# A change to a kernel

A Trainium2 kernel in raw Bass. Each change is traced through the code before it is run; then its result is given, and at the end why.

## The inputs

The reference program's inputs, by name, type and shape:

~~~text
x: float32 [16, 128, 128]
ctx_1024: float32 [16, 128, 128]
L0_attn_Wq: float32 [128, 128]
L0_attn_bq: float32 [128]
L0_attn_Wk: float32 [128, 128]
L0_attn_bk: float32 [128]
L0_attn_Wv: float32 [128, 128]
L0_attn_bv: float32 [128]
L0_attn_Wo: float32 [128, 128]
L0_attn_bo: float32 [128]
L0_xattn_Wq: float32 [128, 128]
L0_xattn_Wk: float32 [128, 128]
L0_xattn_Wv: float32 [128, 128]
L0_xattn_bv: float32 [128]
L0_xattn_Wo: float32 [128, 128]
L0_xattn_bo: float32 [128]
L0_ffn_router_w1: float32 [128, 128]
L0_ffn_router_w2: float32 [128, 16]
L0_ffn_w1: float32 [16, 128, 256]
L0_ffn_w2: float32 [16, 128, 256]
L0_ffn_w3: float32 [16, 256, 128]
~~~

## The kernel

This version passes the check below. Parts that the changes do not touch are left out, as marked.

~~~python
import numpy as np
import concourse.bass as bass
from concourse import mybir
from contextlib import ExitStack
B, S, D = 16, 128, 128
H, HD = 16, 8
E, CAP, F = 16, 32, 256
HT = 4
NG = B // HT
MT = F // 128
EPS = 1e-5
SCALE = HD ** -0.5
MASKED = -1e30
RSQRT_MAGIC = 1597463007
NEWTON = 3
LOW_BITS = 12
C_ID, C_IOTA = 0, 128
C_END = C_IOTA + CAP
WQ, WK, WV, WO, XQ, XK, XV, XO, RW1 = range(9)
BV, BO, XBV, XBO = range(4)
def constants():
    c = np.zeros((128, C_END), np.float32)
    c[:, C_ID:C_ID + 128] = np.eye(128)
    p = np.arange(128)
    c[:, C_IOTA:C_IOTA + CAP] = np.arange(1, CAP + 1)
    own = np.zeros((128, HT), np.float32)
    own[p, (p // HD) % HT] = 1.0
    q, k = p[:, None], p[None, :]
    causal = np.where(k <= q, 0.0, MASKED)
    strict = np.where((k < q) | ((q == 0) & (k == 0)), 0.0, MASKED)
    return np.concatenate([c, own], 1), np.stack([np.eye(128), causal, strict], 1).astype(np.float32)
def decoder_kernel(nc, x, ctx_t, consts, masks, weights, bias_cols, bias_rows, rw2, expert_w, scratch, out):
    f32, f32r, bf16, i32 = mybir.dt.float32, mybir.dt.float32r, mybir.dt.bfloat16, mybir.dt.int32
    ALU, ACT, AX = mybir.AluOpType, mybir.ActivationFunctionType, mybir.AxisListType
    ctx = ExitStack()
    with ctx:
        def sb(name, shape, dt=f32):
            return ctx.enter_context(nc.sbuf_tensor(name, shape, dt))
        def ps(name, shape):
            return ctx.enter_context(nc.psum_tensor(name, shape, f32))
        def sem(name):
            return ctx.enter_context(nc.semaphore(name))
        resid = sb("resid", [128, B, 128])
        kv = sb("kv", [128, 4 * B * 128])
        q_parts = kv[:, 0:1024].rearrange("p (s t) -> p s t", s=2)
        k_parts = kv[:, 1024:2048].rearrange("p (s t) -> p s t", s=2)
# ... lines 47 to 53 left out
        maskf = sb("maskf", [128, 3, 128])
        ident = cst[:, C_ID:C_ID + 128]
        iota = cst[:, C_IOTA:C_IOTA + CAP]
        own = cst[:, C_END:C_END + HT]
        ident_b = sb("ident_b", [128, 128], bf16)
        mask_b = [sb(f"mask_b{i}", [128, HT, 128], bf16) for i in range(2)]
        wt = sb("wt", [128, 9, 128])
        wo_own = [sb(f"wo_own{i}", [128, HT, 128]) for i in range(2)]
        bcol = sb("bcol", [128, 2])
        bq_scaled = sb("bq_scaled", [128, 1])
        brow = sb("brow", [128, 4, 128])
        table_in = sb("table_in", [128, 1])
        table_out = sb("table_out", [128, 4])
        rw2p = sb("rw2p", [128, 32])
        keys_bd = [sb(f"keys_bd{r}", [128, 4, HT, 128], f32r) for r in range(2)]
        values = [sb(f"values{r}", [128, 128]) for r in range(2)]
        probs = [work[:, 4096 + 1024 * u:5120 + 1024 * u].rearrange("p (h k) -> p h k", h=8) for u in (0, 1)]
        probs_t = [work[:, 6144 + 512 * i:6656 + 512 * i] for i in range(4)]
        neg_max = [sb(f"neg_max{u}", [128, 8]) for u in range(2)]
        sums = [sb(f"sums{r}", [128, H]) for r in range(2)]
        rec_small = sb("rec_small", [128, H])
        rec = [sb(f"rec{r}", [128, HT, 4, 32]) for r in range(2)]
        rec_t = [sb(f"rec_t{r}", [128, HT, 128]) for r in range(2)]
        heads = [sb(f"heads{r}", [128, HT, 128]) for r in range(2)]
        bn6 = sb("bn6", [128, B, 6])
        mv = sb("mv", [128, B, 2])
        var = sb("var", [128, B])
        rs = sb("rs", [128, B])
        tmp = sb("tmp", [128, B])
        rsi = sb("rsi", [128, B], i32)
        normed4 = sb("normed4", [128, HT, 128])
        normed4_t = sb("normed4_t", [128, HT, 128])
        ctx4 = sb("ctx4", [128, HT, 128])
        lneg = sb("lneg", [128, NG])
        zsum = sb("zsum", [128, NG])
        top = sb("top", [128, NG, CAP])
        tsum = sb("tsum", [128, NG])
        ones = sb("ones", [128, NG, 128])
        def by_group(area, i):
            return area[:, 512 * i:512 * i + 512].rearrange("p (g t) -> p g t", g=NG)
        norm_t = [by_group(kv, g) for g in range(NG)]
        hid = [by_group(kv, NG + g) for g in range(NG)]
        probs_e, left, picked = [by_group(kv, 2 * NG + i) for i in range(3)]
        norm = work[:, 0:2048].rearrange("p (b d) -> p b d", b=B)
        place = [by_group(work, 4 + i) for i in range(2)]
        place_t = [by_group(work, 6 + i) for i in range(2)]
        sel = [sb(f"sel{r}", [128, E, CAP]) for r in range(3)]
        selw = [sb(f"selw{r}", [128, E, CAP]) for r in range(2)]
        scatter = late[:, :].rearrange("p (b m t) -> p b m t", b=B, m=4)
        exp_in = kv[:, :].rearrange("p (e b c) -> p e b c", e=E, b=B)
# ... lines 104 to 112 left out
        score_p = ps("score_p", [128, 4, HT, 128])
        turn_p = [ps(f"turn_p{i}", [128, HT, 128]) for i in range(2)]
        heads_p = ps("heads_p", [128, HT, 128])
        aux_p = ps("aux_p", [128, HT, 128])
        banks = [score_p[:, i] for i in range(4)] + [turn_p[0][:], turn_p[1][:], heads_p[:], aux_p[:]]
# ... lines 118 to 132 left out
        s_split = sem("s_split")
        s_q_written = sem("s_q_written")
        s_k_written = sem("s_k_written")
# ... lines 136 to 144 left out
        s_rec = sem("s_rec")
        s_rec_turned = sem("s_rec_turned")
        s_rec_copied = sem("s_rec_copied")
        s_turned = sem("s_turned")
        s_turn_copied = sem("s_turn_copied")
        s_turn3_copied = sem("s_turn3_copied")
        s_mixed = sem("s_mixed")
        s_heads = sem("s_heads")
        s_projected = sem("s_projected")
        s_added = sem("s_added")
        s_norm = sem("s_norm")
        s_norm_t = sem("s_norm_t")
        s_norm_tc = sem("s_norm_tc")
        s_hid = sem("s_hid")
        s_hid_s = sem("s_hid_s")
        s_logits = sem("s_logits")
        s_lmax = sem("s_lmax")
        s_lexp = sem("s_lexp")
        s_place = sem("s_place")
        s_place_t = sem("s_place_t")
# ... lines 165 to 171 left out
        s_w = [sem(f"s_w{r}") for r in range(4)]
        s_gate = sem("s_gate")
        s_value = sem("s_value")
        s_silu = sem("s_silu")
        s_act = sem("s_act")
        s_y = sem("s_y")
        s_yc = sem("s_yc")
        s_yd = [sem(f"s_yd{r}") for r in range(2)]
        s_comb = sem("s_comb")
        s_fin = sem("s_fin")
        s_out = sem("s_out")
        COMBINE_BANKS = (6, 7, 0, 1, 2, 3, 4, 5)
        STACKED = 16 * 4
        CONSTS = 16 * 6
        block = ctx.enter_context(nc.Block())
        JOBS = 2 * B
        PREPS = JOBS // HT
        def at_least(n, least):
            return not isinstance(n, int) or n >= least
        def steps(engine, step, slot):
            step(0)
            with engine.Fori(1, 3) as k:
                step(k, SELF)
            step(3)
            step(4)
            with engine.Fori(5, 7) as k:
                step(k, CROSS)
            step(7)
            slot(JOBS, 0, PREPS)
            slot(JOBS + 1, 1, PREPS)
        SELF, CROSS = 0, 1
        KEYS, QUERIES, VALUES, TURN = range(4)
        def kind_of(n, kind):
            return kind if not isinstance(n, int) else SELF if n < B else CROSS
        def has_next(k):
            return not isinstance(k, int) or k < PREPS - 1
        def next_kind(k, kind):
            return kind if not isinstance(k, int) else SELF if k + 1 < NG else CROSS
        def batches_of(q, kind):
            return (q if kind == SELF else q - NG) * HT
        def batches_ahead(k, kind):
            return (k + 2) % NG * HT if isinstance(k, int) else ((2 if kind == SELF else 6) - k) * (B - HT)
        def parity(k, kind):
            return k % 2 if isinstance(k, int) else k * -1 + (2 if kind == SELF else 6)
        def next_parity(k, kind):
            return (k + 1) % 2 if isinstance(k, int) else k - (1 if kind == SELF else 5)
        def newton(vector, engine, cols):
            v, y, w = var[:, cols], rs[:, cols], tmp[:, cols]
            for i in range(NEWTON):
                if i > 0:
                    engine.drain()
                vector.tensor_tensor(w, y, y, ALU.mult)
                engine.drain()
                vector.tensor_tensor(w, w, v, ALU.mult)
                engine.drain()
                vector.tensor_scalar(w, w, -0.5, 1.5, ALU.mult, ALU.add)
                engine.drain()
                last = vector.tensor_tensor(y, y, w, ALU.mult)
            return last
        @block.sync
        def _(sp):
            for g in range(NG):
                sp.dma_start(resid[:, HT * g:HT * g + HT, :],
                             x[HT * g:HT * g + HT].rearrange("b s d -> s b d")).then_inc(s_x[g], 16)
                if g == 0:
                    sp.dma_start(cst[:], consts).then_inc(s_const, 16)
                    sp.dma_start(wt[:], weights).then_inc(s_const, 16)
                    sp.dma_start(maskf[:], masks).then_inc(s_const, 16)
                    sp.dma_start(bcol[:], bias_cols).then_inc(s_const, 16)
                    sp.dma_start(brow[:], bias_rows).then_inc(s_const, 16)
            sp.wait_ge(s_pool_const, 1)
            sp.dma_start(rw2p[:, 0:E], rw2).then_inc(s_const, 16)
            sp.dma_start(ctx_all, ctx_t).then_inc(s_ctx, 16)
            def stack(q, r):
                sp.wait_ge(s_split, q * 2 + 1)
                sp.dma_start(scratch[KEYS], k_parts).then_inc(s_k_written, 16)
                if at_least(q, 2):
                    sp.wait_ge(s_keys, q * 4 - 4)
                sp.wait_ge(s_k_written, q * 16 + 16)
                for s in range(4):
                    sp.dma_start(k_stack[32 * s:32 * s + 32, r].rearrange("p g b t -> p g (b t)"),
                                 scratch[KEYS, :, (0, 1, 0, 1)[s], :].rearrange("(g p) t -> p g t", g=4)).then_inc(s_k_stack, 16)
                sp.wait_ge(s_split, q * 2 + 2)
                sp.dma_start(scratch[QUERIES], q_parts).then_inc(s_q_written, 16)
                sp.wait_ge(s_q_written, q * 16 + 16)
                for b in range(HT):
                    if at_least(q, 1):
                        sp.wait_ge(s_scored, (q * 4 + b) * 2 - 6)
                    for s in range(4):
                        sp.dma_start(q_stack[b][32 * s:32 * s + 32],
                                     scratch[QUERIES, :, (0, 0, 1, 1)[s], 128 * b:128 * b + 128]
                                     .rearrange("(g p) t -> p g t", g=4)).then_inc(s_q_stack[b], 16)
            stack(0, 0)
            stack(1, 1)
            with sp.Fori(1, PREPS // 2) as q2:
                for r in range(2):
                    stack(q2 * 2 + r, r)
            def load(e, e4):
                sp.dma_start(ws[e4][:], expert_w[e]).then_inc(s_w[e4], 16)
            def spread(m, e4):
                sp.wait_ge(s_yc, m * 4 + e4 + 1)
                for b4 in range(HT):
                    dst = exp_out_g[CAP * e4:CAP * e4 + CAP, :, b4, m, :]
                    sp.dma_start(dst, y_s[e4 % 2][CAP * b4:CAP * b4 + CAP, :, :]).then_inc(s_yd[e4 % 2], 16)
            for e4 in range(4):
                load(e4, e4)
            with sp.Fori(0, E // 4 - 1) as m:
                for e4 in range(4):
                    sp.wait_ge(s_y, m * 4 + e4 + 1)
                    load(m * 4 + e4 + 4, e4)
                    spread(m, e4)
            for e4 in range(4):
                spread(E // 4 - 1, e4)
            for g in range(NG):
                sp.wait_ge(s_fin, NG + g + 1)
                sp.dma_start(out[HT * g:HT * g + HT].rearrange("b s d -> s b d"),
                             resid[:, HT * g:HT * g + HT, :]).then_inc(s_out, 16)
            sp.wait_ge(s_out, 16 * NG)
        @block.tensor
        def _(pe):
            pe.wait_ge(s_const, CONSTS)
            def piece(q, i, kind, bank):
# ... lines 294 to 300 left out
                elif i == QUERIES:
                    pe.wait_ge(s_n4c, q + 1)
                    nc.tensor.matmul(bank, wt[:, wq, :], normed4_t[:], start=True, stop=True).then_inc(s_qp, 1)
                elif i == KEYS:
                    if kind == CROSS:
                        pe.wait_ge(s_ctx4, q - NG + 1)
                    else:
                        pe.wait_ge(s_n4c, q + 1)
                    nc.tensor.matmul(bank, wt[:, wk, :], source[:], start=True, stop=True).then_inc(s_kp, 1)
                else:
                    for b in range(HT):
# ... lines 312 to 331 left out
            def turn(n, g):
                if g % 2 == 0:
                    pe.wait_ge(s_exped, n * 2 + g // 2 + 1)
                if g >= 2:
                    pe.wait_ge(s_turn_copied, n * 3 + g - 1)
                elif at_least(n, 1):
                    pe.wait_ge((s_turn_copied, s_turn3_copied)[g], (n * 3, n)[g])
                for j in range(HT):
                    last = nc.tensor.transpose(turn_p[g % 2][:, j, :], probs[g // 2][:, HT * (g % 2) + j, :], ident)
                last.then_inc(s_turned, 1)
            def mix(n, r, g):
                if g == 0:
                    pe.wait_ge(s_v, n + 1)
                    if at_least(n, 1):
                        pe.wait_ge(s_added, n)
                if g < 3:
                    pe.wait_ge(s_turn_copied, n * 3 + g + 1)
                else:
                    pe.wait_ge(s_turn3_copied, n + 1)
                rows = slice(32 * g, 32 * g + 32)
                last = nc.tensor.matmul(heads_p[rows], values[r][:, rows], probs_t[g], start=True, stop=True)
                if g == 3:
                    last.then_inc(s_mixed, 1)
            def turn_rec(n, r, b, k):
                pe.wait_ge(s_rec, n + 1)
                if b == 0 and not (isinstance(k, int) and k == PREPS):
                    pe.wait_ge(s_n4c, k + 2)
                elif not has_next(k):
                    pe.wait_ge(s_rec_copied, n)
                elif b == VALUES + 1:
                    pe.wait_ge(s_v_out, k + 2)
                else:
                    pe.wait_ge(s_qk_out, k * 2 + 2 + b)
                for j in range(HT):
                    last = nc.tensor.transpose(aux_p[:, j, :], rec[r][:, j].rearrange("p g w -> p (g w)"), ident)
                last.then_inc(s_rec_turned, 1)
            def project(n, r, kind):
                pe.wait_ge(s_heads, n + 1)
                for j in range(HT):
                    last = nc.tensor.matmul(heads_p[:, 0, :], heads[r][:, j, :], wo_own[kind][:, j, :],
                                            start=(j == 0), stop=(j == HT - 1))
                last.then_inc(s_projected, 1)
            def slot(n, b, k, kind=None):
                r = b % 2
                has, has1, has2 = not isinstance(n, int) or n < JOBS, at_least(n, 1) and (not isinstance(n, int) or n <= JOBS), at_least(n, 2)
                if has:
                    score(n, b, 0, kind_of(n, kind))
                if has2:
                    project(n - 2, r, kind_of(n - 2 if isinstance(n, int) else n, kind))
                if has1:
                    turn(n - 1, 0)
                    turn(n - 1, 1)
                    turn_rec(n - 1, 1 - r, b, k)
                if has:
                    score(n, b, 1, kind_of(n, kind))
                if has1:
                    mix(n - 1, 1 - r, 0)
                    mix(n - 1, 1 - r, 1)
                    turn(n - 1, 2)
                    turn(n - 1, 3)
                if has_next(k) and has:
                    if has1:
                        pe.wait_ge(s_rec_copied, n)
                    piece(k + 2 if b == TURN else k + 1, b, next_kind(k, kind), aux_p[:])
                if has1:
                    mix(n - 1, 1 - r, 2)
                    mix(n - 1, 1 - r, 3)
            def step(k, kind=None):
                for b in range(HT):
                    slot(k * HT + b, b, k, kind)
            steps(pe, step, slot)
            pe.wait_ge(s_rec_copied, JOBS)
            pe.wait_ge(s_turn3_copied, JOBS)
            nc.tensor.matmul(banks[4], wt[:, RW1, :], normed4_t[:], start=True, stop=True).then_inc(s_hid, 1)
            for g in range(1, NG):
                pe.wait_ge(s_norm, g)
                for b in range(HT):
                    last = nc.tensor.transpose(banks[g][:, b, :], norm[:, HT * g + b, :], ident)
                last.then_inc(s_norm_t, 1)
            for g in range(1, NG):
                pe.wait_ge(s_norm_tc, g)
                nc.tensor.matmul(banks[4 + g], wt[:, RW1, :], norm_t[g], start=True, stop=True).then_inc(s_hid, 1)
            for g in range(NG):
                pe.wait_ge(s_hid_s, g + 1)
                for b in range(HT):
                    last = nc.tensor.matmul(banks[0][32 * b:32 * b + 32, g, :], rw2p[:], hid[g][:, b, :],
                                            start=True, stop=True)
                last.then_inc(s_logits, 1)
            for i in range(2):
                pe.wait_ge(s_place, i + 1)
                for g in range(NG):
                    last = nc.tensor.transpose(banks[1 + i][:, g, :], place[i][:, g, :], ident)
                last.then_inc(s_place_t, 1)
            def gather(b):
                pe.wait_ge(s_sel, b + 1)
                if b >= 2:
                    pe.wait_ge(s_gat_copied, b - 1)
                nc.tensor.matmul(banks[4 + b % 2], norm[:, b, :], sel[b % 3][:], start=True, stop=True).then_inc(s_gathered, 1)
            gather(0)
            for b in range(B):
                if b < B - 1:
# ... lines 433 to 436 left out
                for m in range(4):
                    last = nc.tensor.transpose(banks[6 + b % 2][:, m, :], selw[b % 2][:, 4 * m:4 * m + 4, :], ident)
                last.then_inc(s_scat, 1)
            def gate_value(e, e4):
                pe.wait_ge(s_w[e4], (e - e4) * 4 + 16)
                for m in range(MT):
                    if not (isinstance(e, int) and e == 0):
                        pe.wait_ge(s_act, e * MT + m - 1)
                    cols = slice(128 * m, 128 * m + 128)
                    nc.tensor.matmul(banks[m], w1s[e4][:, cols], exp_in[:, e], start=True, stop=True).then_inc(s_gate, 1)
                    nc.tensor.matmul(banks[2 + m], w2s[e4][:, cols], exp_in[:, e], start=True, stop=True).then_inc(s_value, 1)
            def outputs(e, e4):
                r = e4 % 2
                pe.wait_ge(s_act, e * MT + MT)
                if not (isinstance(e, int) and e < 2):
                    pe.wait_ge(s_yc, e - 1)
                for g in range(NG):
                    for m in range(MT):
                        last = nc.tensor.matmul(banks[4 + r][:, g, :], act_s[r][:, m, 128 * g:128 * g + 128],
                                                w3s[e4][:, m, :], start=(m == 0), stop=(m == MT - 1))
                last.then_inc(s_y, 1)
# ... lines 458 to 467 left out
            def combine(g, bank, ms):
                for b in range(HT):
                    for m in ms:
                        last = nc.tensor.matmul(banks[bank][:, b, :], scatter[:, HT * g + b, m, :], exp_out[:, HT * g + b, m, :],
                                                start=(m == ms[0]), stop=(m == ms[-1]))
                last.then_inc(s_comb, 1)
# ... lines 474 to 484 left out
        def _(act):
            def load_table(i, function):
                nc.scalar.activation(table_out[:, i:i + 1], table_in[:], function)
            act.wait_ge(s_pool_const, 1)
            load_table(0, ACT.Exp)
            act.wait_ge(s_const, CONSTS)
            def piece(q, i, kind, bank):
                if i == TURN:
                    act.wait_ge(s_n4t, q + 1)
                    if at_least(q, 1):
                        act.wait_ge(s_qp, q)
                        act.wait_ge(s_vp, q)
                    nc.scalar.copy(normed4_t[:], bank).then_inc(s_n4c, 1)
                elif i in (QUERIES, KEYS):
                    done, stacked = ((s_kp, [s_k_stack]), (s_qp, s_q_stack))[i]
                    act.wait_ge(done, q + 1)
                    if at_least(q, 1):
                        for stack in stacked:
                            act.wait_ge(stack, q * STACKED)
                    to, bank = (k_parts, q_parts)[i][:, 1, :], bank.rearrange("p b t -> p (b t)")
                    if kind == SELF:
                        last = nc.scalar.activation(to, bank, ACT.Identity, bias=(bcol[:, 1:2], bq_scaled[:])[i],
                                                    scale=(1.0, SCALE)[i])
                    else:
                        last = nc.scalar.activation(to, bank, ACT.Copy, scale=(1.0, SCALE)[i])
                    last.then_inc(s_qk_out, 1)
            piece(0, TURN, SELF, banks[0])
            act.wait_ge(s_dve_const, 1)
            piece(0, KEYS, SELF, banks[1])
            piece(0, QUERIES, SELF, banks[2])
            piece(1, TURN, SELF, aux_p[:])
            def exps(n, r, u):
                act.wait_ge(s_maxed, n * 2 + u + 1)
                if at_least(n, 1):
                    act.wait_ge(s_turned, n * 4 + 2 * u - 2)
                if at_least(n, 2) and u == 0:
                    act.wait_ge(s_rec, n - 1)
                for h in range(8):
                    last = nc.scalar.activation(probs[u][:, h, :], score_p[:, 2 * u + h // HT, h % HT, :], ACT.Exp,
                                                bias=neg_max[u][:, h:h + 1], accum_out=sums[r][:, 8 * u + h:8 * u + h + 1])
                last.then_inc(s_exped, 1)
            def slot(n, b, k, kind=None):
                has = not isinstance(n, int) or n < JOBS
                has1 = at_least(n, 1) and (not isinstance(n, int) or n <= JOBS)
                if has:
                    exps(n, b % 2, 0)
                if at_least(n, 1) and (not isinstance(n, int) or n <= JOBS):
                    act.wait_ge(s_rec_turned, n)
                    if at_least(n, 3):
                        act.wait_ge(s_heads, n - 2)
                    nc.scalar.copy(rec_t[1 - b % 2][:], aux_p[:]).then_inc(s_rec_copied, 1)
                if has1:
                    act.wait_ge(s_turned, n * 4)
                    nc.scalar.copy(probs_t[3], turn_p[1][:].rearrange("p a b -> p (a b)")).then_inc(s_turn3_copied, 1)
                if has:
                    exps(n, b % 2, 1)
                    if has_next(k) and b != VALUES:
                        piece(k + 2 if b == TURN else k + 1, b, next_kind(k, kind), aux_p[:])
            def step(k, kind=None):
                for b in range(HT):
                    slot(k * HT + b, b, k, kind)
            steps(act, step, slot)
            load_table(1, ACT.Silu)
            for g in range(1, NG):
                act.wait_ge(s_norm_t, g)
                nc.scalar.copy(norm_t[g], banks[g]).then_inc(s_norm_tc, 1)
            for g in range(NG):
                act.wait_ge(s_hid, g + 1)
                nc.scalar.activation(hid[g], banks[4 + g], ACT.Silu).then_inc(s_hid_s, 1)
            load_table(2, ACT.Exp)
            for g in range(NG):
                if g == 0:
                    act.wait_ge(s_lmax, 1)
                nc.scalar.activation(probs_e[:, g, :], banks[0][:, g, :], ACT.Exp, bias=lneg[:, g:g + 1],
                                     accum_out=zsum[:, g:g + 1]).then_inc(s_lexp, 1)
            load_table(3, ACT.Silu)
            act.wait_ge(s_place_t, 2)
            nc.scalar.copy(place_t[1], banks[2]).then_inc(s_place_c, 1)
            with act.Fori(0, B // 2) as b2:
                for r in range(2):
                    act.wait_ge(s_gathered, b2 * 2 + r + 1)
                    nc.scalar.copy(exp_in[:, :, b2 * 2 + r, :],
                                   banks[4 + r].rearrange("p a b -> p (a b)").rearrange("p (e c) -> p e c", e=E)
                                   ).then_inc(s_gat_copied, 1)
            def silu(e):
                for m in range(MT):
                    act.wait_ge(s_gate, e * MT + m + 1)
                    if not (isinstance(e, int) and e == 0):
                        act.wait_ge(s_act, e * MT + m - 1)
                    nc.scalar.activation(gate_s[m][:], banks[m], ACT.Silu).then_inc(s_silu, 1)
            def copy_out(e, e4):
                act.wait_ge(s_y, e + 1)
                if not (isinstance(e, int) and e < 2):
                    act.wait_ge(s_yd[e4 % 2], (e - e4) * 8 * HT + 16 * HT * (e4 // 2))
                nc.scalar.copy(y_s[e4 % 2][:], banks[4 + e4 % 2]).then_inc(s_yc, 1)
            silu(0)
            for e4 in range(3):
                silu(e4 + 1)
                copy_out(e4, e4)
            with act.Fori(1, E // 4) as m4:
                for e4 in range(4):
                    silu(m4 * 4 + e4)
                    if e4 == 0:
                        act.wait_ge(s_y, m4 * 4)
                        act.wait_ge(s_yd[1], m4 * 32 * HT - 16 * HT)
                        nc.scalar.copy(y_s[1][:], banks[5]).then_inc(s_yc, 1)
                    else:
                        copy_out(m4 * 4 + e4 - 1, e4 - 1)
            copy_out(E - 1, 3)
        @block.gpsimd
        def _(pool):
            nc.gpsimd.memset(table_in[:], 0.0)
            nc.gpsimd.memset(rw2p[:], 0.0).then_inc(s_pool_const, 1)
            nc.gpsimd.memset(ones[:, :, 1:128], 1.0)
            nc.gpsimd.memset(ones[:, :, 0:1], 0.0).then_inc(s_pool_const, 1)
            def add_bias(q, kind):
                pool.wait_ge(s_n4, q + 1)
                group = resid[:, bass.ds(batches_of(q, kind), HT), :]
                row = brow[:, BO if kind == SELF else XBO, :].unsqueeze(1).broadcast_to([128, HT, 128])
                nc.gpsimd.tensor_tensor(group, group, row, ALU.add).then_inc(s_biased, 1)
            def fetch_keys(n, r, b, stacked, ring):
                pool.wait_ge(s_k_stack, stacked * STACKED)
                if at_least(n, 2):
                    pool.wait_ge(s_scored, n * 2 - 2)
                nc.gpsimd.tensor_tensor(keys_bd[r][:], k_stack[:, ring, :, b, :].unsqueeze(2).broadcast_to([128, 4, HT, 128]),
                                        own.unsqueeze(1).unsqueeze(3).broadcast_to([128, 4, HT, 128]), ALU.mult
                                        ).then_inc(s_keys, 1)
            def fetch_values(n, r, kind, k):
                pool.wait_ge(s_v_out, k + 1)
                if at_least(n, 2):
                    pool.wait_ge(s_mixed, n - 1)
                nc.gpsimd.tensor_copy(values[r][:], vt[:, n if kind == SELF else n - B, :]).then_inc(s_v, 1)
            pool.wait_ge(s_const, CONSTS)
            fetch_keys(0, 0, 0, 1, 0)
            add_bias(0, SELF)
            def step(k, kind=None):
                for b in range(HT):
                    n = k * HT + b
                    fetch_values(n, b % 2, kind_of(n, kind), k)
                    if b == 0 and has_next(k) and next_kind(k, kind) == CROSS:
                        group = ctx_all[:, bass.ds(k + 1 - NG, 1), :]
                        pool.wait_ge(s_ctx, 16)
                        nc.gpsimd.tensor_copy(ctx4[:].rearrange("p b t -> p (b t)").unsqueeze(1), group).then_inc(s_ctx4, 1)
                    if b < 3:
                        fetch_keys(n + 1, (b + 1) % 2, b + 1, k + 1, parity(k, kind))
# ... lines 630 to 639 left out
            def no_slot(n, b, k):
                pass
            steps(pool, step, no_slot)
            pool.wait_ge(s_place_c, 1)
            for b in range(B):
# ... lines 645 to 648 left out
                nc.gpsimd.tensor_tensor(selw[b % 2][:], sel[b % 3][:], weight.unsqueeze(2).broadcast_to([128, E, CAP]),
                                        ALU.mult).then_inc(s_selw, 1)
        @block.vector
        def _(dve):
            def stats(first, col):
                for i in range(HT):
                    nc.vector.bn_stats(bn6[:, col + i, :], resid[:, first + i, :])
                dve.drain()
                for i in range(HT):
                    nc.vector.bn_aggr(mv[:, col + i, :], bn6[:, col + i, :])
            def first_guess(cols):
                v, i = var[:, cols], rsi[:, cols]
                dve.drain()
                nc.vector.tensor_scalar(v, mv[:, cols, 1], EPS, None, ALU.add)
                dve.drain()
                nc.vector.tensor_scalar(i, v.bitcast(i32), 1, None, ALU.logical_shift_right)
                dve.drain()
                return nc.vector.tensor_scalar(rs[:, cols].bitcast(i32), i, -1.0, float(RSQRT_MAGIC), ALU.mult, ALU.add)
            def rsqrt(cols):
                first_guess(cols)
                dve.drain()
                newton(nc.vector, dve, cols)
                dve.drain()
            def normalise(first, col, target=None, count=0):
                if not (isinstance(count, int) and count == 0):
                    dve.wait_ge(s_n4t, count)
                for b in range(HT):
                    last = nc.vector.tensor_scalar((normed4 if target is None else target)[:, b, :], resid[:, first + b, :], mv[:, bass.ds(col + b, 1), 0],
                                                   rs[:, bass.ds(col + b, 1)], ALU.subtract, ALU.mult)
                return last
# ... lines 679 to 686 left out
            for i, w in enumerate((WO, XO)):
                last = nc.vector.tensor_tensor(wo_own[i][:], wt[:, w, :].unsqueeze(1).broadcast_to([128, HT, 128]),
                                               own.unsqueeze(2).broadcast_to([128, HT, 128]), ALU.mult)
            nc.vector.tensor_scalar(bq_scaled[:], bcol[:, 0:1], SCALE, None, ALU.mult).then_inc(s_dve_const, 1)
            def values_out(q, kind, bank):
                dve.wait_ge(s_vp, q + 1)
                row = brow[:, BV if kind == SELF else XBV, :].unsqueeze(1).broadcast_to([128, HT, 128])
                nc.vector.tensor_tensor(vt[:, bass.ds(batches_of(q, kind), HT), :], bank, row, ALU.add).then_inc(s_v_out, 1)
            def split(q, i):
                parts = (k_parts, q_parts)[i]
                dve.wait_ge(s_qk_out, q * 2 + i + 1)
                high, low = parts[:, 0, :], parts[:, 1, :]
                nc.vector.tensor_scalar(high.bitcast(i32), low.bitcast(i32), LOW_BITS, LOW_BITS,
                                        ALU.logical_shift_right, ALU.logical_shift_left)
                dve.drain()
                nc.vector.tensor_tensor(low, low, high, ALU.subtract).then_inc(s_split, 1)
            split(0, KEYS)
            split(0, QUERIES)
            values_out(0, SELF, banks[3])
            for g in range(1, NG):
                dve.wait_ge(s_x[g], 16)
# ... lines 708 to 710 left out
            def maximum(n, u):
                dve.wait_ge(s_scored, n * 2 + u + 1)
                nc.vector.tensor_reduce(neg_max[u][:], score_p[:, 2 * u:2 * u + 2].rearrange("p a h k -> p (a h) k"),
                                        AX.X, ALU.max, negate=True).then_inc(s_maxed, 1)
            def copy_turned(n, g):
                dve.wait_ge(s_turned, n * 4 + g + 1)
                nc.vector.tensor_copy(probs_t[g], turn_p[g % 2][:].rearrange("p a b -> p (a b)")).then_inc(s_turn_copied, 1)
            def slot(n, b, k, kind=None):
                r = b % 2
                has, has1, has2 = not isinstance(n, int) or n < JOBS, at_least(n, 1) and (not isinstance(n, int) or n <= JOBS), at_least(n, 2)
                ahead = has and has_next(k)
                if has:
                    maximum(n, 0)
                if has1:
                    dve.wait_ge(s_exped, n * 2)
                    nc.vector.reciprocal(rec_small[:], sums[1 - r][:])
                    dve.drain()
                    if at_least(n, 3):
                        dve.wait_ge(s_rec_turned, n - 2)
                    nc.vector.tensor_copy(rec[1 - r][:], rec_small[:].rearrange("p (g j) -> p j g", j=HT).unsqueeze(3)
                                          .broadcast_to([128, HT, 4, 32])).then_inc(s_rec, 1)
                if has2:
                    batch = n - 2 if kind_of(n - 2 if isinstance(n, int) else n, kind) == SELF else n - 2 - B
                    if b == 2:
                        dve.wait_ge(s_biased, k + 1)
                    dve.wait_ge(s_projected, n - 1)
                    nc.vector.tensor_tensor(resid[:, batch, :], heads_p[:, 0, :], resid[:, batch, :], ALU.add).then_inc(s_added, 1)
                if ahead and b in (QUERIES + 1, KEYS + 1):
                    split(k + 1, b - 1)
                if has1:
                    copy_turned(n - 1, 0)
                    copy_turned(n - 1, 1)
                if has:
                    maximum(n, 1)
                if has1:
                    copy_turned(n - 1, 2)
                if ahead and b == VALUES:
                    values_out(k + 1, next_kind(k, kind), aux_p[:])
                if has1:
                    dve.wait_ge(s_rec_copied, n)
                    dve.wait_ge(s_mixed, n)
                    nc.vector.tensor_tensor(heads[1 - r][:], heads_p[:], rec_t[1 - r][:], ALU.mult).then_inc(s_heads, 1)
                if ahead and b == 0:
                    stats(batches_ahead(k, kind), 0)
                    first_guess(slice(0, HT)).then_inc(s_stats, 1)
                elif ahead and b == 2:
                    dve.wait_ge(s_rs, k + 1)
                    normalise(batches_ahead(k, kind), 0, count=k + 2).then_inc(s_n4, 1)
                elif has and not has_next(k) and b < 3:
                    stats(b * HT, b * HT)
                    if b == 2:
                        first_guess(slice(0, 3 * HT)).then_inc(s_stats, 1)
                if isinstance(n, int) and n == JOBS:
                    dve.wait_ge(s_rs, PREPS)
                    for g in range(3):
                        last = normalise(g * HT, g * HT, norm[:, HT * g:HT * g + HT])
                        if g > 0:
                            last.then_inc(s_norm, 1)
            def step(k, kind=None):
                for b in range(HT):
                    slot(k * HT + b, b, k, kind)
            steps(dve, step, slot)
            dve.wait_ge(s_added, JOBS)
            stats(B - HT, B - HT)
            rsqrt(slice(B - HT, B))
            normalise(B - HT, B - HT, norm[:, B - HT:B]).then_inc(s_norm, 1)
            dve.wait_ge(s_logits, NG)
            nc.vector.tensor_reduce(lneg[:], banks[0], AX.X, ALU.max, negate=True).then_inc(s_lmax, 1)
            for i in range(CAP // 8):
                source = probs_e if i == 0 else left
                for g in range(NG):
                    if i == 0:
                        dve.wait_ge(s_lexp, g + 1)
                    nc.vector.max(top[:, g, 8 * i:8 * i + 8], source[:, g, :])
                dve.drain()
                for g in range(NG):
                    nc.vector.match_replace(left[:, g, :], top[:, g, 8 * i:8 * i + 8], source[:, g, :], -1.0)
                dve.drain()
            nc.vector.tensor_scalar(picked, left, 0.0, None, ALU.is_lt)
            nc.vector.reduce_sum(tsum[:], top[:], AX.X)
            dve.drain()
            dve.wait_ge(s_pool_const, 2)
            nc.vector.tensor_tensor_scan(left.rearrange("p g t -> p (g t)"), ones[:].rearrange("p g t -> p (g t)"),
                                         picked.rearrange("p g t -> p (g t)"), 0.0, ALU.mult, ALU.add)
            nc.vector.scalar_tensor_tensor(tsum[:], zsum[:], 1e-9, tsum[:], ALU.mult, ALU.add)
            dve.drain()
            nc.vector.tensor_tensor(place[0], left, picked, ALU.mult).then_inc(s_place, 1)
            nc.vector.reciprocal(tsum[:], tsum[:])
            dve.drain()
            for g in range(NG):
                last = nc.vector.scalar_tensor_tensor(place[1][:, g, :], probs_e[:, g, :], tsum[:, g:g + 1],
                                                      picked[:, g, :], ALU.mult, ALU.mult)
            last.then_inc(s_place, 1)
            dve.wait_ge(s_place_t, 1)
            nc.vector.tensor_copy(place_t[0], banks[1])
            dve.drain()
            def select(b):
                if b >= 3:
                    dve.wait_ge(s_selw, b - 2)
                    dve.wait_ge(s_gathered, b - 2)
                slots = place_t[0][:, b // HT, 32 * (b % HT):32 * (b % HT) + E]
                nc.vector.tensor_tensor(sel[b % 3][:], slots.unsqueeze(2).broadcast_to([128, E, CAP]),
                                        iota.unsqueeze(1).broadcast_to([128, E, CAP]), ALU.is_equal).then_inc(s_sel, 1)
            select(0)
            select(1)
            for b in range(B):
                if b < B - 2:
                    select(b + 2)
                dve.wait_ge(s_scat, b + 1)
                nc.vector.tensor_copy(scatter[:, b, :, :], banks[6 + b % 2]).then_inc(s_scat_copied, 1)
            def activate(e, r):
                for m in range(MT):
                    dve.wait_ge(s_silu, e * MT + m + 1)
                    dve.wait_ge(s_value, e * MT + m + 1)
                    if not (isinstance(e, int) and e < 2):
                        dve.wait_ge(s_y, e - 1)
                    nc.vector.tensor_tensor(act_s[r][:, m, :], gate_s[m][:], banks[2 + m].rearrange("p a b -> p (a b)"),
                                            ALU.mult).then_inc(s_act, 1)
            activate(0, 0)
            activate(1, 1)
# ... lines 831 to 833 left out
            for i in range(2 * NG):
# ... lines 835 to 837 left out
                tokens = resid[:, HT * (i % NG):HT * (i % NG) + HT, :]
                nc.vector.tensor_tensor(tokens, banks[COMBINE_BANKS[i]], tokens, ALU.add).then_inc(s_fin, 1)
def kernel(x, ctx_1024, L0_attn_Wq, L0_attn_bq, L0_attn_Wk, L0_attn_bk, L0_attn_Wv, L0_attn_bv, L0_attn_Wo, L0_attn_bo,
           L0_xattn_Wq, L0_xattn_Wk, L0_xattn_Wv, L0_xattn_bv, L0_xattn_Wo, L0_xattn_bo,
# ... lines 842 to 863 left out
    aps = {k: nc.dram_tensor(k, v.shape, mybir.dt.from_np(v.dtype), kind="ExternalInput").ap() for k, v in arrays.items()}
    out = nc.dram_tensor("out", (B, S, D), mybir.dt.float32, kind="ExternalOutput").ap()
    scratch = nc.dram_tensor("scratch", (2, 128, 2, HT * S), mybir.dt.float32, kind="Internal").ap()
# ... lines 867 to 869 left out
~~~

## The check

Each version is built for the chip and then run in the instruction-level simulator with its race detector on. The run must end, and the outputs must be finite and agree with the reference within bounds. A version can fail by a data race, a semaphore race, a deadlock, NaN or inf, wrong values, a read of memory that it has not written, or a refusal by the build. The simulator fills memory that was never written with NaN and refuses most reads of bytes that still belong to an earlier tile.

## Change 1, to the kernel above

~~~diff
--- before.py
+++ after.py
@@ -72,8 +72,8 @@
         neg_max = [sb(f"neg_max{u}", [128, 8]) for u in range(2)]
         sums = [sb(f"sums{r}", [128, H]) for r in range(2)]
         rec_small = sb("rec_small", [128, H])
-        rec = [sb(f"rec{r}", [128, HT, 4, 32]) for r in range(2)]
-        rec_t = [sb(f"rec_t{r}", [128, HT, 128]) for r in range(2)]
+        rec = [sb(f"rec{r}", [128, H, HD]) for r in range(2)]
+        rec_t = [sb(f"rec_t{r}", [128, 128]) for r in range(2)]
         heads = [sb(f"heads{r}", [128, HT, 128]) for r in range(2)]
         bn6 = sb("bn6", [128, B, 6])
         mv = sb("mv", [128, B, 2])
@@ -181,6 +181,8 @@
         s_fin = sem("s_fin")
         s_out = sem("s_out")
         COMBINE_BANKS = (6, 7, 0, 1, 2, 3, 4, 5)
+        def logit_bank(g):
+            return banks[0] if g < NG - 1 else banks[4]
         STACKED = 16 * 4
         CONSTS = 16 * 6
         block = ctx.enter_context(nc.Block())
@@ -242,17 +244,17 @@
             sp.wait_ge(s_pool_const, 1)
             sp.dma_start(rw2p[:, 0:E], rw2).then_inc(s_const, 16)
             sp.dma_start(ctx_all, ctx_t).then_inc(s_ctx, 16)
-            def stack(q, r):
-                sp.wait_ge(s_split, q * 2 + 1)
-                sp.dma_start(scratch[KEYS], k_parts).then_inc(s_k_written, 16)
+            def write_parts(q, i):
+                sp.wait_ge(s_split, q * 2 + i + 1)
+                sp.dma_start(scratch[i], (k_parts, q_parts)[i]).then_inc((s_k_written, s_q_written)[i], 16)
+            def stack_keys(q, r):
                 if at_least(q, 2):
                     sp.wait_ge(s_keys, q * 4 - 4)
                 sp.wait_ge(s_k_written, q * 16 + 16)
                 for s in range(4):
                     sp.dma_start(k_stack[32 * s:32 * s + 32, r].rearrange("p g b t -> p g (b t)"),
                                  scratch[KEYS, :, (0, 1, 0, 1)[s], :].rearrange("(g p) t -> p g t", g=4)).then_inc(s_k_stack, 16)
-                sp.wait_ge(s_split, q * 2 + 2)
-                sp.dma_start(scratch[QUERIES], q_parts).then_inc(s_q_written, 16)
+            def stack_queries(q):
                 sp.wait_ge(s_q_written, q * 16 + 16)
                 for b in range(HT):
                     if at_least(q, 1):
@@ -261,7 +263,15 @@
                         sp.dma_start(q_stack[b][32 * s:32 * s + 32],
                                      scratch[QUERIES, :, (0, 0, 1, 1)[s], 128 * b:128 * b + 128]
                                      .rearrange("(g p) t -> p g t", g=4)).then_inc(s_q_stack[b], 16)
-            stack(0, 0)
+            def stack(q, r):
+                write_parts(q, KEYS)
+                stack_keys(q, r)
+                write_parts(q, QUERIES)
+                stack_queries(q)
+            write_parts(0, KEYS)
+            write_parts(0, QUERIES)
+            stack_keys(0, 0)
+            stack_queries(0)
             stack(1, 1)
             with sp.Fori(1, PREPS // 2) as q2:
                 for r in range(2):
@@ -362,9 +372,7 @@
                     pe.wait_ge(s_v_out, k + 2)
                 else:
                     pe.wait_ge(s_qk_out, k * 2 + 2 + b)
-                for j in range(HT):
-                    last = nc.tensor.transpose(aux_p[:, j, :], rec[r][:, j].rearrange("p g w -> p (g w)"), ident)
-                last.then_inc(s_rec_turned, 1)
+                nc.tensor.transpose(aux_p[:, 0, :], rec[r][:].rearrange("p h i -> p (h i)"), ident).then_inc(s_rec_turned, 1)
             def project(n, r, kind):
                 pe.wait_ge(s_heads, n + 1)
                 for j in range(HT):
@@ -400,23 +408,34 @@
                 for b in range(HT):
                     slot(k * HT + b, b, k, kind)
             steps(pe, step, slot)
-            pe.wait_ge(s_rec_copied, JOBS)
-            pe.wait_ge(s_turn3_copied, JOBS)
-            nc.tensor.matmul(banks[4], wt[:, RW1, :], normed4_t[:], start=True, stop=True).then_inc(s_hid, 1)
-            for g in range(1, NG):
+            def turn_tokens(g):
                 pe.wait_ge(s_norm, g)
                 for b in range(HT):
                     last = nc.tensor.transpose(banks[g][:, b, :], norm[:, HT * g + b, :], ident)
                 last.then_inc(s_norm_t, 1)
-            for g in range(1, NG):
-                pe.wait_ge(s_norm_tc, g)
-                nc.tensor.matmul(banks[4 + g], wt[:, RW1, :], norm_t[g], start=True, stop=True).then_inc(s_hid, 1)
-            for g in range(NG):
+            def hidden(g):
+                if g > 0:
+                    pe.wait_ge(s_norm_tc, g)
+                nc.tensor.matmul(banks[4 + g], wt[:, RW1, :], (norm_t[g] if g else normed4_t[:]), start=True, stop=True).then_inc(s_hid, 1)
+            def logits(g):
                 pe.wait_ge(s_hid_s, g + 1)
                 for b in range(HT):
-                    last = nc.tensor.matmul(banks[0][32 * b:32 * b + 32, g, :], rw2p[:], hid[g][:, b, :],
+                    last = nc.tensor.matmul(logit_bank(g)[32 * b:32 * b + 32, g, :], rw2p[:], hid[g][:, b, :],
                                             start=True, stop=True)
                 last.then_inc(s_logits, 1)
+            pe.wait_ge(s_rec_copied, JOBS)
+            pe.wait_ge(s_turn3_copied, JOBS)
+            pe.wait_ge(s_added, JOBS)
+            hidden(0)
+            for g in range(1, NG - 1):
+                turn_tokens(g)
+            for g in range(1, NG - 1):
+                hidden(g)
+            for g in range(NG - 1):
+                logits(g)
+            turn_tokens(NG - 1)
+            hidden(NG - 1)
+            logits(NG - 1)
             for i in range(2):
                 pe.wait_ge(s_place, i + 1)
                 for g in range(NG):
@@ -532,7 +551,7 @@
                     act.wait_ge(s_rec_turned, n)
                     if at_least(n, 3):
                         act.wait_ge(s_heads, n - 2)
-                    nc.scalar.copy(rec_t[1 - b % 2][:], aux_p[:]).then_inc(s_rec_copied, 1)
+                    nc.scalar.copy(rec_t[1 - b % 2][:], aux_p[:, 0, :]).then_inc(s_rec_copied, 1)
                 if has1:
                     act.wait_ge(s_turned, n * 4)
                     nc.scalar.copy(probs_t[3], turn_p[1][:].rearrange("p a b -> p (a b)")).then_inc(s_turn3_copied, 1)
@@ -544,19 +563,26 @@
                 for b in range(HT):
                     slot(k * HT + b, b, k, kind)
             steps(act, step, slot)
-            load_table(1, ACT.Silu)
-            for g in range(1, NG):
+            def copy_tokens(g):
                 act.wait_ge(s_norm_t, g)
                 nc.scalar.copy(norm_t[g], banks[g]).then_inc(s_norm_tc, 1)
-            for g in range(NG):
+            def silu_hidden(g):
                 act.wait_ge(s_hid, g + 1)
                 nc.scalar.activation(hid[g], banks[4 + g], ACT.Silu).then_inc(s_hid_s, 1)
+            def exp_logits(g):
+                act.wait_ge(s_lmax, 1 if g < NG - 1 else 2)
+                nc.scalar.activation(probs_e[:, g, :], logit_bank(g)[:, g, :], ACT.Exp, bias=lneg[:, g:g + 1],
+                                     accum_out=zsum[:, g:g + 1]).then_inc(s_lexp, 1)
+            load_table(1, ACT.Silu)
+            for g in range(1, NG - 1):
+                copy_tokens(g)
+            for g in range(NG - 1):
+                silu_hidden(g)
+            copy_tokens(NG - 1)
+            silu_hidden(NG - 1)
             load_table(2, ACT.Exp)
             for g in range(NG):
-                if g == 0:
-                    act.wait_ge(s_lmax, 1)
-                nc.scalar.activation(probs_e[:, g, :], banks[0][:, g, :], ACT.Exp, bias=lneg[:, g:g + 1],
-                                     accum_out=zsum[:, g:g + 1]).then_inc(s_lexp, 1)
+                exp_logits(g)
             load_table(3, ACT.Silu)
             act.wait_ge(s_place_t, 2)
             nc.scalar.copy(place_t[1], banks[2]).then_inc(s_place_c, 1)
@@ -727,8 +753,7 @@
                     dve.drain()
                     if at_least(n, 3):
                         dve.wait_ge(s_rec_turned, n - 2)
-                    nc.vector.tensor_copy(rec[1 - r][:], rec_small[:].rearrange("p (g j) -> p j g", j=HT).unsqueeze(3)
-                                          .broadcast_to([128, HT, 4, 32])).then_inc(s_rec, 1)
+                    nc.vector.tensor_copy(rec[1 - r][:], rec_small[:].unsqueeze(2).broadcast_to([128, H, HD])).then_inc(s_rec, 1)
                 if has2:
                     batch = n - 2 if kind_of(n - 2 if isinstance(n, int) else n, kind) == SELF else n - 2 - B
                     if b == 2:
@@ -749,7 +774,8 @@
                 if has1:
                     dve.wait_ge(s_rec_copied, n)
                     dve.wait_ge(s_mixed, n)
-                    nc.vector.tensor_tensor(heads[1 - r][:], heads_p[:], rec_t[1 - r][:], ALU.mult).then_inc(s_heads, 1)
+                    nc.vector.tensor_tensor(heads[1 - r][:], heads_p[:], rec_t[1 - r][:].unsqueeze(1).broadcast_to([128, HT, 128]),
+                                            ALU.mult).then_inc(s_heads, 1)
                 if ahead and b == 0:
                     stats(batches_ahead(k, kind), 0)
                     first_guess(slice(0, HT)).then_inc(s_stats, 1)
@@ -774,18 +800,22 @@
             stats(B - HT, B - HT)
             rsqrt(slice(B - HT, B))
             normalise(B - HT, B - HT, norm[:, B - HT:B]).then_inc(s_norm, 1)
-            dve.wait_ge(s_logits, NG)
-            nc.vector.tensor_reduce(lneg[:], banks[0], AX.X, ALU.max, negate=True).then_inc(s_lmax, 1)
-            for i in range(CAP // 8):
-                source = probs_e if i == 0 else left
-                for g in range(NG):
-                    if i == 0:
-                        dve.wait_ge(s_lexp, g + 1)
-                    nc.vector.max(top[:, g, 8 * i:8 * i + 8], source[:, g, :])
-                dve.drain()
-                for g in range(NG):
-                    nc.vector.match_replace(left[:, g, :], top[:, g, 8 * i:8 * i + 8], source[:, g, :], -1.0)
-                dve.drain()
+            def largest(groups):
+                dve.wait_ge(s_logits, groups[-1] + 1)
+                nc.vector.tensor_reduce(lneg[:, groups[0]:groups[-1] + 1], logit_bank(groups[0])[:, groups[0]:groups[-1] + 1, :],
+                                        AX.X, ALU.max, negate=True).then_inc(s_lmax, 1)
+                for i in range(CAP // 8):
+                    source = probs_e if i == 0 else left
+                    for g in groups:
+                        if i == 0:
+                            dve.wait_ge(s_lexp, g + 1)
+                        nc.vector.max(top[:, g, 8 * i:8 * i + 8], source[:, g, :])
+                    dve.drain()
+                    for g in groups:
+                        nc.vector.match_replace(left[:, g, :], top[:, g, 8 * i:8 * i + 8], source[:, g, :], -1.0)
+                    dve.drain()
+            largest(range(NG - 1))
+            largest(range(NG - 1, NG))
             nc.vector.tensor_scalar(picked, left, 0.0, None, ALU.is_lt)
             nc.vector.reduce_sum(tsum[:], top[:], AX.X)
             dve.drain()
~~~

### Trace

**Step 1. Hunks in order.**
- `rec` becomes [128, 16, 8] and `rec_t` [128, 128], both SBUF.
- `logit_bank(g)`: bank 0 for g = 0..2, bank 4 for g = 3.
- SP: `stack` is cut into `write_parts`, `stack_keys` and `stack_queries`. For q = 0 both writes to `scratch` go first.
- PE `turn_rec`: one transpose into `aux_p[:, 0, :]`.
- PE tail: new wait `s_added >= JOBS`, group 3 handled last, its logits in bank 4.
- ACT: `rec_t` copy narrowed. Tail reordered, `s_lmax` waits of 1 and 2.
- DVE: `rec` broadcast, `heads` product with a broadcast `rec_t`, top-32 search split into groups 0..2 and group 3.

**Step 2. Is the reciprocal still at the right row?** `mix` writes `heads_p[rows]` with rows 32g..32g+31 from `values[r][:, rows]` and `probs_t[g]`, so row 32g+w, column block j holds head 4g+j's probabilities against value column 32g+w. The old `rec_t[32g+w, j, t]` was 1/sum of head 4g+j. The new `rec[t, h, i] = rec_small[t, h]`, flattened, puts head h at columns 8h..8h+7, so `rec_t[p, t]` is head p//8. For p = 32g+8j'+i that is head 4g+j'. It agrees with the old value only where j = j'. `project` uses `wo_own`, made with `own[p, (p // HD) % HT] = 1.0`, which is zero for j ≠ j'. For p = 45: g = 1, j' = 1, head 5; 45//8 = 5. The other blocks are multiplied by zero. Could they be infinite? Each exponent has its row maximum subtracted, so a sum is at least about 1 and the reciprocal at most about 1. The product is finite, and the zeros remove it.

**Step 3. Shapes and operands.** `rec_small[:].unsqueeze(2)` is [128, 16, 1] broadcast to [128, 16, 8], equal to `rec[1 - r][:]`. The transpose input is [128, 128] fp32, output 128 fp32 columns in one bank. The `heads` product reads one PSUM input, `heads_p`, and one SBUF input with a zero step in the middle; VectorE may take one tensor input from PSUM. ACT copies [128, 128] to [128, 128].

**Step 4. Do the recycled buffers keep their guards?** `rec` is rewritten after `dve.wait_ge(s_rec_turned, n - 2)`. At n = 3 this asks for 1, the transpose of job 0, whose buffer has parity 0, as job 2's has. `rec_t` is rewritten after `act.wait_ge(s_heads, n - 2)`. The single transpose increments `s_rec_turned` once per job as the last of four did. The counts hold at n = 1, at a middle trip and at n = 32.

**Step 5. Does the new SP order block at q = 0?** `write_parts(0, KEYS)` waits for `s_split` 1 and `write_parts(0, QUERIES)` for 2. DVE issues `split(0, KEYS)` and `split(0, QUERIES)` in sequence, needing `s_qk_out` 1 and 2. ACT's two pieces at q = 0 skip the stack waits through `at_least(q, 1)`. No printed line of this chain needs `s_k_stack`. PE's first piece calls and `score` are left out in part, but a score also needs the queries. The stacks then wait for `s_k_written` 16 and `s_q_written` 16.

**Step 6. Is `scratch` overwritten early at q = 1?** `write_parts(1, KEYS)` needs `s_split` 3, from a split that needs `s_qk_out` 3, from ACT's keys piece, which waits for `s_k_stack` 64: all four loads of q = 0. Queries wait for each `s_q_stack` at 64. The index i picks `scratch[0]` with `k_parts` and `scratch[1]` with `q_parts`, as KEYS = 0 and QUERIES = 1.

**Step 7. PE tail, banks before first use.** `s_added` gains one per slot n = 2..33, 32 in all, so the new wait is met. Turning group 3 used to come before `hidden(2)` and brought the wait `s_norm` 3 with it. Does bank 6 (`heads_p`) lose its guard? `s_norm` 2 comes in slot 32, before the last addition in slot 33 reads bank 6. The line `pe.wait_ge(s_added, JOBS)` closes this. Bank 7 is covered by `s_rec_copied` 32, bank 5 by `s_turn3_copied` 32, bank 4 by mix(31, 2)'s wait for `s_turn_copied` 96, and banks 0..3 by turn(31, 2)'s wait for `s_exped` 64.

**Step 8. Tail run by hand for a deadlock.** PE: hidden 0; turn 1, 2 (`s_norm` 1, 2); hidden 1, 2 (`s_norm_tc` 1, 2); logits 0..2 (`s_hid_s` 1..3); turn 3 (`s_norm` 3); hidden 3 (`s_norm_tc` 3); logits 3 (`s_hid_s` 4). ACT: copies 1, 2; silu 0..2; copy 3; silu 3; exps 0..2 at `s_lmax` 1; exp 3 at 2. DVE increments `s_norm` to 3 before `largest`, then waits for `s_logits` 3, sets `s_lmax` 1, waits for `s_lexp` 1..3, then `s_logits` 4, `s_lmax` 2, `s_lexp` 4. ACT's copy and Silu of group 3 depend on nothing inside `largest`, so no cycle forms. Each semaphore has one incrementing engine.

**Step 9. Bank conflicts in the overlap.** While DVE and then ACT read bank 0, PE writes banks 3, 7 and 4. The Trainium skill's PSUM page makes two engines in one bank and quadrant a collision even for reads, so bank 0's two readers matter: exps wait for `s_lmax` 1. PE's last write there is counted by `s_logits` 3. Bank 4's old content was read by silu 0, and `s_hid_s` 4 is waited for before logits 3. DVE reads bank 4 after `s_logits` 4, ACT after `s_lmax` 2. DVE's second reduce comes after `s_lexp` 3. `start=True` clears bits, not data, and no logits group accumulates, so the finished columns of bank 0 survive.

**Step 10. SBUF in the split search.** `probs_e`, `left` and `picked` are kv columns 4096..5631; `norm_t` and `hid` lie in 0..4095. ACT or PE work on group 3 therefore misses DVE's groups 0..2. `lneg[:, 3:4]` is [128, 1] from a [128, 1, 128] input. Drains stand between `max`, `match_replace` and the next round, and after the last `match_replace` before `picked`. `zsum` is complete through `s_lexp` 4. kv's earlier users are done, as hidden 0 now follows all additions.

**Step 11. Bank reuse afterwards.** Place transposes use banks 1 and 2, whose copies were waited for by `s_norm_tc`. `gather(0)` takes bank 4: exp 3 precedes `s_lexp` 4, then DVE's `s_place` and `s_sel`, for which PE waits. Buffers defined in the left-out lines are not judged.

**Step 12. Weighing.** No step leaves a fault. The riskiest new access is PE's hidden(2) into bank 6, ahead of the group 3 turn; `pe.wait_ge(s_added, JOBS)` closes it. Next comes logits 3 in bank 4, closed by `s_hid_s` 4 and `s_lmax` 2. The forecast is that the version passes, with the remainder for left-out lines.

Verdict before the run: it passes the check (chance of passing: 91 in 100).

### Result

The version passed the check.

## Why change 1 passed

A near version failed with a data race:

~~~text
PsumBankConflict: PSUM bank conflict (core 0): PE WRITE(score_p) and the earlier Activation READ(score_p) both use PSUM bank 0, partitions 0-31, and nothing orders them: the earlier instruction is Activation instruction #614 and engine PE is only synchronized with Activation instructions through #610.
Prior Instruction I-3337 : ACT Activation wait:S[s_lmax]>=1 out=[dt.float32@kv_set+4352:[[8192, 128], [1, 128]], dt.float32@zsum_set+2:[[4, 128], [1, 1]]] in=[dt.float32@score_p_set+256:[[2048, 128], [1, 128]], dt.float32@lneg_set+2:[[4, 128], [1, 1]], 1, 0] func=ActivationFunctionType.Exp  update:S[s_lexp]++1
[cut]
~~~

From that version to this one:

~~~diff
--- before.py
+++ after.py
@@ -182,4 +182,6 @@
         s_out = sem("s_out")
         COMBINE_BANKS = (6, 7, 0, 1, 2, 3, 4, 5)
+        def logit_bank(g):
+            return banks[0] if g < NG - 1 else banks[4]
         STACKED = 16 * 4
         CONSTS = 16 * 6
@@ -419,5 +421,5 @@
                 pe.wait_ge(s_hid_s, g + 1)
                 for b in range(HT):
-                    last = nc.tensor.matmul(banks[0][32 * b:32 * b + 32, g, :], rw2p[:], hid[g][:, b, :],
+                    last = nc.tensor.matmul(logit_bank(g)[32 * b:32 * b + 32, g, :], rw2p[:], hid[g][:, b, :],
                                             start=True, stop=True)
                 last.then_inc(s_logits, 1)
@@ -570,5 +572,5 @@
             def exp_logits(g):
                 act.wait_ge(s_lmax, 1 if g < NG - 1 else 2)
-                nc.scalar.activation(probs_e[:, g, :], banks[0][:, g, :], ACT.Exp, bias=lneg[:, g:g + 1],
+                nc.scalar.activation(probs_e[:, g, :], logit_bank(g)[:, g, :], ACT.Exp, bias=lneg[:, g:g + 1],
                                      accum_out=zsum[:, g:g + 1]).then_inc(s_lexp, 1)
             load_table(1, ACT.Silu)
@@ -801,5 +803,5 @@
             def largest(groups):
                 dve.wait_ge(s_logits, groups[-1] + 1)
-                nc.vector.tensor_reduce(lneg[:, groups[0]:groups[-1] + 1], banks[0][:, groups[0]:groups[-1] + 1, :],
+                nc.vector.tensor_reduce(lneg[:, groups[0]:groups[-1] + 1], logit_bank(groups[0])[:, groups[0]:groups[-1] + 1, :],
                                         AX.X, ALU.max, negate=True).then_inc(s_lmax, 1)
                 for i in range(CAP // 8):
~~~

The easiest place to break was `logits(3)`, which now runs while the exponentials of groups 0..2 read bank 0. PE's last wait before it is `pe.wait_ge(s_hid_s, g + 1)`, value 4; the waits for `s_norm` 3 and `s_norm_tc` 3 just before it do not cover the exponentials either. ACT issues `silu_hidden(NG - 1)` before every `exp_logits`, so that count says nothing about the exponentials.

In the near version `logits(3)` wrote `banks[0]`. The message names PE's write and Activation #614, which waits for `s_lmax` 1 and writes kv column 4352 = 4096 + 2·128, the exponential of group 2. PE was ordered only through #610, likely the group 3 Silu. Different columns did not help. The message and the skill's PSUM page agree on the deciding rule: two engines on one bank and quadrant must be ordered, whatever the columns.

`return banks[0] if g < NG - 1 else banks[4]` moves all three group 3 accesses to bank 4. Its previous reader, Silu 0, is covered by `s_hid_s` 4. The reduce waits for `s_logits` 4 and the exponential for `s_lmax` 2. `gather(0)` reuses bank 4 only after `s_place` and `s_sel`, which DVE raises after `s_lexp` 4. The earlier kernel finished all four logit groups before any exponential. A chip run is not run.

The trace in hindsight. The forecast was right. Step 9 decided it: bank 4 for group 3, `s_hid_s` 4 before the write, `s_logits` 4 and `s_lmax` 2 before the reads. Not one step's conclusion is false. Step 12 ranked `hidden(2)` in bank 6 above the logits, while the near run failed at the logits. Step 10's column ranges do not by themselves cover exponential 3, which writes kv columns 4480..4607; they miss groups 0..2 because each group has its own 128 columns. Steps 5, 10 and 11 rest partly on left-out lines (`piece`, `score`, the buffer layout). The pass settles the doubts about start-up order and buffer overlap for the simulator.

To carry over. When a batched PSUM stage is split so that one group's matmul overlaps another group's readers, check by bank and quadrant, not by column, that the matmul's waits cover the last reader; a count raised earlier on that reader's engine does not.
